# A change to a kernel

A Trainium2 kernel in Tile. Each change is traced through the code before it is run; then its result is given, and at the end why.

## The inputs

The reference program's inputs, by name, type and shape:

~~~text
x: float32 [16, 256, 256]
ctx_1024: float32 [16, 256, 256]
mask_BxS2_bk1: bool [16, 256]
L0_attn_A: float32 [64, 64]
L0_attn_Bm: float32 [256, 64]
L0_attn_W_imp: float32 [256, 64]
L0_attn_W_router: float32 [64, 256]
L0_attn_compress: float32 [64, 256, 128]
L0_attn_K: float32 [8192, 128]
L0_attn_V: float32 [8192, 256]
L0_xattn_Wq: float32 [256, 1024]
L0_xattn_Wkv: float32 [256, 2048]
L0_xattn_Wo: float32 [1024, 256]
L0_xattn_bo: float32 [256]
L0_ffn_controller: float32 [256, 32, 4]
L0_ffn_f1: float32 [256, 32, 4, 32]
L0_ffn_bias: float32 [32, 4, 32]
L0_ffn_f2: float32 [32, 4, 32, 256]
~~~

## The kernel

This version passes the check below. Parts that the changes do not touch are left out, as marked.

~~~python
# ... lines 1 to 4 stand in the diff
from concourse._compat import with_exitstack
F32 = mybir.dt.float32
FR = mybir.dt.float32r
BF = mybir.dt.bfloat16
U32 = mybir.dt.uint32
U8 = mybir.dt.uint8
AF = mybir.ActivationFunctionType
ALU = mybir.AluOpType
AX = mybir.AxisListType
PSUM = bass.MemoryType.PSUM
DRAM = bass.MemoryType.DRAM
B, S, D, T = 16, 256, 256, 4096
NT = T // 128
R, NC, NK, SD = 128, 64, 8192, 64
H, DH = 16, 64
E5 = 148.4131591025766
EM5 = 0.006737946999085467
@with_exitstack
def decoder(ctx, tc, x, xT, cT, mT, AT, BmT, WiT, WrT, comp, KT, V, Wq, Wkv, Wo, bo,
            ctl, f1, fb, f2, ident, tie, bd4, out):
    nc = tc.nc
    vec, act, pool, pe, sp = nc.vector, nc.scalar, nc.gpsimd, nc.tensor, nc.sync
    def mm3(ps, lh, ll, rh, rl, start, stop):
        pe.matmul(ps, lh, rh, start=start, stop=False)
        pe.matmul(ps, lh, rl, start=False, stop=False)
        pe.matmul(ps, ll, rh, start=False, stop=stop)
    cst = ctx.enter_context(tc.tile_pool(name="cst", bufs=1))
    dr = ctx.enter_context(tc.tile_pool(name="dr", bufs=1, space=DRAM))
    idt = cst.tile([128, 128], F32, name="idt")
    sp.dma_start(idt, ident)
    mhalf = cst.tile([128, 1], F32, name="mhalf")
# ... lines 36 to 46 stand in the diff
    itd = dr.tile([128, 128, D], F32, name="itd")
    def layernorm(dst, y, sm):
        st = sm.tile([128, 6], F32, name="ln_st", tag="ln_st")
        vec.bn_stats(st, y)
        mv = sm.tile([128, 2], F32, name="ln_mv", tag="ln_mv")
        vec.bn_aggr(mv, st)
        rs = sm.tile([128, 1], F32, name="ln_rs", tag="ln_rs")
        pool.tensor_scalar(rs, mv[:, 1:2], 1e-5, None, ALU.add)
        pool.tensor_tensor(rs, rs, mhalf, ALU.pow)
        vec.tensor_scalar(dst, y, mv[:, 0:1], rs, ALU.subtract, ALU.mult)
    def routing():
        with tc.tile_pool(name="cmp", bufs=1) as cp, ExitStack() as es:
            p1 = es.enter_context(tc.tile_pool(name="p1", bufs=1))
            pw = es.enter_context(tc.tile_pool(name="p1w", bufs=2))
            ps_c = es.enter_context(tc.tile_pool(name="ps_c", bufs=2, space=PSUM))
            ps_r = es.enter_context(tc.tile_pool(name="ps_r", bufs=2, space=PSUM))
            ps_a = es.enter_context(tc.tile_pool(name="ps_a", bufs=1, space=PSUM))
            xh = p1.tile([128, 2, T], FR, name="xh")
            xl = p1.tile([128, 2, T], FR, name="xl")
            wr = p1.tile([128, 2, 128], FR, name="wr")
            wrf = p1.tile([128, 2, 64], F32, name="wrf")
            sp.dma_start(wrf, WrT.rearrange("(c p) n -> p c n", p=128))
            Tk = p1.tile([64, 128], F32, name="T1")
            sp.dma_start(Tk[:, 0:64], AT)
            sp.dma_start(Tk[:, 64:128], AT)
            bmt = p1.tile([64, 256], F32, name="bmt")
            sp.dma_start(bmt, BmT)
            wit = p1.tile([64, 256], F32, name="wit")
            sp.dma_start(wit, WiT)
            for g in range(8):
                xf = pw.tile([128, 2, 512], F32, name="xf")
                sp.dma_start(xf, xT[:, g * 512:(g + 1) * 512].rearrange("(c p) t -> p c t", p=128))
                act.copy(xh[:, :, g * 512:(g + 1) * 512], xf)
                vec.tensor_tensor(xl[:, :, g * 512:(g + 1) * 512], xf, xh[:, :, g * 512:(g + 1) * 512], ALU.subtract)
            act.copy(wr[:, :, 0:64], wrf)
            vec.tensor_tensor(wr[:, :, 64:128], wrf, wr[:, :, 0:64], ALU.subtract)
            ch, cl = [], []
            for c in range(8):
                cf = cp.tile([128, 2048], F32, name="cf", bufs=2)
                sp.dma_start(cf, comp[:, c * 2048:(c + 1) * 2048])
                h_ = cp.tile([128, 2048], FR, name="ch", bufs=3)
                l_ = cp.tile([128, 2048], FR, name="cl", bufs=3)
                ch.append((cf, h_))
                cl.append(l_)
            def split_comp(c):
                cf, h_ = ch[c]
                act.copy(h_, cf)
                vec.tensor_tensor(cl[c], cf, h_, ALU.subtract)
            def powers(Tm, nm):
                st = p1.tile([128, 16, 64], F32, name=f"st{nm}")
                vec.tensor_copy(st[0:64, 0, :], idt[0:64, 0:64])
                vec.tensor_copy(st[64:128, 0, :], idt[64:128, 64:128])
                m = 1
                while m < 16:
                    ps = ps_c.tile([128, 512], F32, name="chain", tag="chain")
                    pe.matmul(ps[:, 0:m * 64], Tm, st[0:64, 0:m, :].rearrange("p k e -> p (k e)"), start=True, stop=True)
                    vec.tensor_copy(st[:, m:2 * m, :].rearrange("p k e -> p (k e)"), ps[:, 0:m * 64])
                    ps2 = ps_c.tile([128, 512], F32, name="chain", tag="chain")
                    pe.matmul(ps2[0:64, 0:128], st[0:64, m, :], Tm, start=True, stop=True)
# ... lines 106 to 109 left out
                return st, Tm
# ... lines 111 to 113 left out
            for dc in range(2):
                for hf in range(2):
# ... lines 116 to 119 left out
                    act.copy(W2[:, dc, hf * 8:hf * 8 + 8, 0:64], psv)
                    vec.tensor_tensor(W2[:, dc, hf * 8:hf * 8 + 8, 64:128], psv, W2[:, dc, hf * 8:hf * 8 + 8, 0:64], ALU.subtract)
            vps = ps_a.tile([128, 256], F32, name="vps")
            n = 0
            for i in range(16):
                for dc in range(2):
                    for src in (xh, xl):
# ... lines 127 to 142 left out
            for dc in range(2):
                vec.tensor_copy(hpm[:, dc, 0:976:65], hpp[:, dc, :])
                vec.tensor_tensor(hpm[:, dc, 32:1008:65], hpp[:, dc, :], hpm[:, dc, 0:976:65], ALU.subtract)
            ips = ps_a.tile([64, 256], F32, name="ips")
            n = 0
            for b in range(B):
                for dc in range(2):
                    for src in (xh, xl):
# ... lines 151 to 154 left out
            act.copy(il, ips[32:48, :])
            lg = p1.tile([16, 256], F32, name="lg")
            vec.tensor_tensor(lg, ips[0:16, :], il, ALU.add)
            nm = p1.tile([16, 1], F32, name="nm")
            vec.tensor_reduce(nm, lg, AX.X, ALU.max)
            vec.tensor_scalar(nm, nm, -1.0, None, ALU.mult)
            ss = p1.tile([16, 1], F32, name="ss")
            act.activation(il, lg, AF.Exp, bias=nm, accum_out=ss)
            vec.reciprocal(ss, ss)
            vec.tensor_scalar(il, il, ss, None, ALU.mult)
# ... lines 165 to 168 left out
            for g in range(NT // 4):
                rp = ps_r.tile([128, 4, 2, 64], F32, name="rp")
                for k in range(4):
                    t = g * 4 + k
                    n = 0
                    for dc in range(2):
                        for src in (xh, xl):
# ... lines 176 to 178 left out
                vec.tensor_reduce(er[:, g * 4:g * 4 + 4, :], rp.rearrange("p k a n -> p k n a"), AX.X, ALU.add)
            mx = p1.tile([128, NT], F32, name="mx")
            vec.tensor_reduce(mx, er, AX.X, ALU.max)
            vec.tensor_tensor(er, er, mx.unsqueeze(2).broadcast_to([128, NT, 64]), ALU.subtract)
            ed = p1.tile([128, NT, 2, 64], F32, name="ed")
            for a in range(2):
                act.activation(ed[:, :, a, :], er, AF.Exp)
            vec.tensor_reduce(mx, ed[:, :, 0, :], AX.X, ALU.add)
            vec.reciprocal(mx, mx)
            rI = p1.tile([128, 2, 16], F32, name="rI")
            vec.tensor_tensor(rI, tps, mx.rearrange("p (b h) -> p h b", h=2), ALU.mult)
            nps = ps_a.tile([128, 64], F32, name="nps", tag="hps")
            for b in range(B):
                for hf in range(2):
                    pe.matmul(nps[:, b:b + 1], ed[:, b * 2 + hf].rearrange("p a n -> p (a n)"),
                              rI[:, hf, b:b + 1], start=(hf == 0), stop=(hf == 1))
            nw = p1.tile([128, 16], F32, name="nw")
            vec.tensor_copy(nw, nps[:, 0:16])
            on = p1.tile([64, 128], F32, name="on")
            pool.memset(on, 1.0)
            sps = ps_a.tile([128, 64], F32, name="sps", tag="vps")
            pe.matmul(sps[:, 0:16], on, nw[0:64, :], start=True, stop=True)
            rn = p1.tile([128, 16], F32, name="rn")
            vec.tensor_scalar(rn, sps[:, 0:16], 1e-8, None, ALU.add)
            vec.reciprocal(rn, rn)
            vec.tensor_tensor(nw, nw, rn, ALU.mult)
            w2 = cp.tile([128, 64], FR, name="w2")
            pool.memset(w2.bitcast(F32), 0.0)
            for g in range(2):
                r = slice(g * 64, g * 64 + 64)
                vec.tensor_copy(w2[r, g * 16:g * 16 + 16], nw[r, :])
                vec.tensor_tensor(w2[r, 32 + g * 16:48 + g * 16], nw[r, :], w2[r, g * 16:g * 16 + 16], ALU.subtract)
            for hl, src in enumerate((xh, xl)):
                for dc in range(2):
                    sp.dma_start(xsp[:, hl, dc, :], src.bitcast(F32)[:, dc, :])
            es.close()
            with tc.tile_pool(name="ps_s", bufs=4, space=PSUM) as ps_s, tc.tile_pool(name="so", bufs=2) as sop:
                for c in range(8):
                    split_comp(c)
                    so = sop.tile([64, 2048], F32, name="so")
                    for k in range(4):
                        ps = ps_s.tile([64, 512], F32, name="scp")
                        pe.matmul(ps, w2, ch[c][1][:, k * 512:(k + 1) * 512], start=True, stop=False)
                        pe.matmul(ps, w2, cl[c][:, k * 512:(k + 1) * 512], start=False, stop=True)
                        if k % 2 == 0:
                            act.copy(so[:, k * 512:(k + 1) * 512], ps)
                        else:
                            vec.tensor_copy(so[:, k * 512:(k + 1) * 512], ps)
                    sp.dma_start(scd.rearrange("l c b p r -> (l c b) p r")[:, c * 16:(c + 1) * 16, :],
                                 so.rearrange("q (p r) -> q p r", r=128))
    def layer_a():
        with ExitStack() as es:
            ent = lambda **k: es.enter_context(tc.tile_pool(**k))
            kp = ent(name="a_k", bufs=1, side="right")
            KTh = kp.tile([128, NK], FR, name="KTh")
            KTl = kp.tile([128, NK], FR, name="KTl")
            wqh = kp.tile([128, 2, 1024], FR, name="wqh")
            wql = kp.tile([128, 2, 1024], FR, name="wql")
            with tc.tile_pool(name="a_l", bufs=2) as lp:
                for c in range(4):
                    kf = lp.tile([128, 2048], F32, name="kf")
                    sl = slice(c * 2048, c * 2048 + 2048)
# ... lines 241 to 247 stand in the diff
            sm = ent(name="a_sm", bufs=3)
            psS = ent(name="psS", bufs=2, space=PSUM)
            psP = ent(name="psP", bufs=4, space=PSUM)
            def stage_split(hdst, ldst, src_f):
                act.copy(hdst, src_f)
# ... lines 253 to 263 stand in the diff
                sp.dma_start(f, Wq[dc * 128:(dc + 1) * 128, o:o + 512])
# ... lines 265 to 277 stand in the diff
                for dc in range(2):
# ... lines 279 to 322 stand in the diff
                sch = tp.tile([128, 2, 128], FR, name="sch")
                scl = tp.tile([128, 2, 128], FR, name="scl")
                stage_split(sch, scl, sc[:, 0])
                ps = psP.tile([128, 512], F32, name="pj")
                for dc in range(2):
# ... lines 328 to 404 stand in the diff
            cb = ent(name="b_c", bufs=1)
            lp = ent(name="b_l", bufs=2)
# ... lines 407 to 427 stand in the diff
            vec.tensor_tensor(ctl_, fv, cth, ALU.subtract)
            bob = cb.tile([128, D], F32, name="bob")
            sp.dma_start(bob, bo.rearrange("(a d) -> a d", a=1).broadcast_to([128, D]))
            tieb = cb.tile([128, 32], F32, name="tieb")
            sp.dma_start(tieb, tie.rearrange("(a d) -> a d", a=1).broadcast_to([128, 32]))
            mu = cb.tile([128, 2, 16], U8, name="mu")
            sp.dma_start(mu, mT.rearrange("(c p) b -> p c b", p=128))
            ub = cb.tile([128, 2, 16], F32, name="ub")
            vec.tensor_copy(ub, mu)
            vec.tensor_scalar(ub, ub, E5 - EM5, EM5, ALU.mult, ALU.add)
            vts = []
            for k in range(2):
                vh = cb.tile([128, 2, H, 128], FR, name=f"vh{k}")
# ... lines 441 to 506 stand in the diff
                    sp.dma_start(x2d[b][ts_, :], y)
                    hl = op.tile([128, 2, D], FR, name="hl")
                    act.copy(hl[:, 0, :], y)
                    pool.tensor_tensor(hl[:, 1, :], y, hl[:, 0, :], ALU.subtract)
                    sp.dma_start(x2s[b][ts_], hl.bitcast(F32))
                    pt = psO.tile([128, 512], F32, name="po")
                    for dc in range(2):
                        pe.transpose(pt[:, dc * 128:(dc + 1) * 128], y[:, dc * 128:(dc + 1) * 128], idt)
                    ptv = pt[:, 0:256].rearrange("p (c t) -> p c t", c=2)
                    act.copy(x2T[0][:, :, ts_], ptv)
                    vec.tensor_tensor(x2T[1][:, :, ts_], ptv, x2T[0][:, :, ts_], ALU.subtract)
# ... lines 518 to 530 stand in the diff
            cf = ent(name="f_c", bufs=1)
            dp = ent(name="f_d", bufs=2)
            wk = ent(name="f_w", bufs=2)
            sm = ent(name="f_sm", bufs=3)
            psD = ent(name="psD", bufs=2, space=PSUM)
            psI = ent(name="psI", bufs=2, space=PSUM)
            psN = ent(name="psN", bufs=2, space=PSUM)
            psT = ent(name="psT", bufs=2, space=PSUM)
            m4 = cf.tile([128, 4], F32, name="m4")
            sp.dma_start(m4, bd4)
            fbt = cf.tile([128, 32], F32, name="fbt")
            sp.dma_start(fbt, fb)
            pn = cf.tile([128, NT, 128], BF, name="pn")
            for b in range(B):
                pm = wk.tile([128, 256], F32, name="pm")
                sp.dma_start(pm, pmd[b])
                for tt in range(2):
                    ps = psT.tile([128, 512], F32, name="pt")
                    pe.transpose(ps[:, 0:128], pm[:, tt * 128:(tt + 1) * 128], idt)
                    act.copy(pn[:, b * 2 + tt, :], ps[:, 0:128])
            for hf in range(2):
                dsp = dp.tile([128, 2, 64, 128], F32, name="dsp")
                for t in range(NT):
                    xs = wk.tile([128, 2, D], FR, name="xs", bufs=3)
                    sp.dma_start(xs.bitcast(F32), x2s[t // 2][(t % 2) * 128:(t % 2) * 128 + 128])
                    bdt = wk.tile([128, 4, 64], FR, name="bdt")
                    vec.tensor_tensor(bdt, pn[:, t, hf * 64:hf * 64 + 64].unsqueeze(1).broadcast_to([128, 4, 64]),
                                      m4.unsqueeze(2).broadcast_to([128, 4, 64]), ALU.mult)
                    ps = psD.tile([128, 2, 256], F32, name="pd")
                    for dc in range(2):
                        for hl in range(2):
                            pe.matmul(ps[:, dc, :], xs[:, hl, dc * 128:(dc + 1) * 128], bdt.rearrange("p g e -> p (g e)"),
                                      start=(hl == 0), stop=(hl == 1))
                    src = ps.rearrange("p c (g e) -> p c e g", g=4)
                    if t % 2 == 0:
                        act.copy(dsp[:, :, :, t * 4:t * 4 + 4], src)
                    else:
                        vec.tensor_copy(dsp[:, :, :, t * 4:t * 4 + 4], src)
                for k in range(16):
                    kb = hf * 16 + k
                    f1t = wk.tile([128, 2, 128], F32, name="f1t", bufs=3)
                    sp.dma_start(f1t, f1[:, kb * 128:(kb + 1) * 128].rearrange("(c p) n -> p c n", p=128))
                    f2f = wk.tile([128, D], F32, name="f2f", bufs=3)
                    sp.dma_start(f2f, f2[kb * 128:(kb + 1) * 128, :])
                    f2h = wk.tile([128, D], FR, name="f2h")
                    f2l = wk.tile([128, D], FR, name="f2l")
                    act.copy(f2h, f2f)
                    pool.tensor_tensor(f2l, f2f, f2h, ALU.subtract)
                    ps = psI.tile([128, 128], F32, name="pi")
                    for e in range(4):
                        for dc in range(2):
                            pe.matmul(ps[e * 32:(e + 1) * 32, :], f1t[:, dc, e * 32:(e + 1) * 32],
                                      dsp[:, dc, k * 4 + e, :], start=(dc == 0), stop=(dc == 1),
                                      tile_position=(0, e * 32))
# ... lines 585 to 589 left out
                    pool.tensor_tensor(il, inn, ih, ALU.subtract)
                    bh = wk.tile([128, 4, 128], FR, name="bh")
                    bl = wk.tile([128, 4, 128], FR, name="bl")
                    for eng, dst, src in ((vec, bh, ih), (pool, bl, il)):
                        eng.tensor_tensor(dst, src.unsqueeze(1).broadcast_to([128, 4, 128]),
                                          m4.unsqueeze(2).broadcast_to([128, 4, 128]), ALU.mult)
                    it = wk.tile([128, 4, D], F32, name="it")
                    for e2 in range(2):
                        pq = psN.tile([128, 2, 256], F32, name="pn")
                        for e in range(2):
                            mm3(pq[:, e, :], bh[:, e2 * 2 + e, :], bl[:, e2 * 2 + e, :], f2h, f2l, True, True)
                        if e2 == 0:
                            act.copy(it[:, 0:2, :], pq)
# ... lines 603 to 605 left out
            for t in range(NT):
                pm = wk.tile([128, 128], F32, name="pm2", bufs=3)
                sp.dma_start(pm, pmd[t // 2][:, (t % 2) * 128:(t % 2) * 128 + 128])
                ii = wk.tile([128, 4, D], F32, name="ii", bufs=3)
                sp.dma_start(ii, itd[t * 4:(t + 1) * 4].rearrange("g e d -> e g d"))
                x2 = wk.tile([128, D], F32, name="x2", bufs=3)
# ... lines 612 to 616 left out
                y = wk.tile([128, D], F32, name="y", bufs=3)
                vec.tensor_tensor(y, ps[:, 0:256], x2, ALU.add)
                layernorm(y, y, sm)
# ... lines 620 to 624 left out
def kernel(x, ctx_1024, mask_BxS2_bk1, L0_attn_A, L0_attn_Bm, L0_attn_W_imp, L0_attn_W_router, L0_attn_compress,
           L0_attn_K, L0_attn_V, L0_xattn_Wq, L0_xattn_Wkv, L0_xattn_Wo, L0_xattn_bo, L0_ffn_controller,
           L0_ffn_f1, L0_ffn_bias, L0_ffn_f2):
    import numpy as np
    import concourse.bacc as bacc
    from concourse.bass_utils import run_bass_kernel_spmd
    a = lambda v: np.asarray(v)
    x2 = a(x).reshape(T, D)
    host = {
        "x": x2,
        "xT": x2.T,
        "cT": a(ctx_1024).reshape(T, D).T,
# ... lines 637 to 646 left out
        "Wo": a(L0_xattn_Wo),
        "bo": a(L0_xattn_bo),
        "ctl": a(L0_ffn_controller).reshape(D, 128),
        "f1": a(L0_ffn_f1).reshape(D, 4096),
        "fb": a(L0_ffn_bias).reshape(32, 128).T,
        "f2": a(L0_ffn_f2).reshape(4096, D),
# ... lines 653 to 658 left out
    for name, v in host.items():
        v = np.ascontiguousarray(v)
        arrays[f"in_{name}_dram"] = v
        args.append(nc.dram_tensor(f"in_{name}_dram", v.shape, mybir.dt.from_np(v.dtype), kind="ExternalInput").ap())
    args.append(nc.dram_tensor("out_0_dram", (T, D), F32, kind="ExternalOutput").ap())
# ... lines 664 to 666 left out
    return r.results[0]["out_0_dram"].reshape(B, S, D)
~~~

## The check

Each version is built for the chip and then run in the instruction-level simulator with its race detector on. The run must end, and the outputs must be finite and agree with the reference within bounds. A version can fail by a data race, a semaphore race, a deadlock, NaN or inf, wrong values, a read of memory that it has not written, or a refusal by the build. The simulator fills memory that was never written with NaN and refuses most reads of bytes that still belong to an earlier tile. Tile gives a tile its slot at its first write; tiles of one tag take their slots in the order in which the code first writes them, while other ready work may be reordered; a deadlock over slots is found when the kernel is built.

## Change 1, to the kernel above

~~~diff
--- before.py
+++ after.py
@@ -1,4 +1,5 @@
 from contextlib import ExitStack
+from functools import partial
 import concourse.bass as bass
 import concourse.tile as tile
 from concourse import mybir
@@ -36,11 +37,13 @@
     pool.memset(mhalf, -0.5)
     xsp = dr.tile([128, 2, 2, T], F32, name="xsp")
     scd = dr.tile([2, 2, B, 128, 128], F32, name="scd")
-    wks = dr.tile([2, 128, 2, 2048], F32, name="wks")
+    wks = dr.tile([128, 2, 2, 2048], F32, name="wks")
     x1d = [dr.tile([256, D], F32, name=f"x1d{b}") for b in range(B)]
-    qsd = [dr.tile([2, 64, H, S], F32, name=f"qsd{b}") for b in range(B)]
-    ksd = [dr.tile([2, 64, H, 512], F32, name=f"ksd{p}") for p in range(B // 2)]
+    qsd = [dr.tile([2, 8, 128, S], F32, name=f"qsd{b}") for b in range(B)]
+    ksd = [dr.tile([2, 8, 128, 512], F32, name=f"ksd{p}") for p in range(B // 2)]
     vsd = [dr.tile([2, 512, 1024], F32, name=f"vsd{p}") for p in range(B // 2)]
+    zd = [dr.tile([2048], F32, name=f"zd{m}") for m in range(2 * B)]
+    rd = [dr.tile([2048], F32, name=f"rd{m}") for m in range(2 * B)]
     x2d = [dr.tile([256, D], F32, name=f"x2d{b}") for b in range(B)]
     x2s = [dr.tile([256, 2, D], F32, name=f"x2s{b}") for b in range(B)]
     pmd = [dr.tile([128, 256], F32, name=f"pmd{b}") for b in range(B)]
@@ -241,7 +244,7 @@
                     sp.dma_start(kf, KT[:, sl])
                     act.copy(KTh[:, sl], kf)
                     vec.tensor_tensor(KTl[:, sl], kf, KTh[:, sl], ALU.subtract)
-            sp_ = ent(name="a_s", bufs=2)
+            ssp = ent(name="a_s", bufs=2)
             wp = ent(name="a_w", bufs=2)
             gp = ent(name="a_g", bufs=8)
             tp = ent(name="a_t", bufs=1)
@@ -253,11 +256,10 @@
                 pool.tensor_tensor(ldst, src_f, hdst, ALU.subtract)
             def evac_split(ps):
                 f = tp.tile([128, 512], F32, name="sf", bufs=2)
-                h_ = tp.tile([128, 512], FR, name="sh", bufs=2)
-                l_ = tp.tile([128, 512], FR, name="sl", bufs=2)
+                t = tp.tile([128, 2, 512], FR, name="st", bufs=2)
                 act.copy(f, ps)
-                stage_split(h_, l_, f)
-                return h_, l_
+                stage_split(t[:, 0, :], t[:, 1, :], f)
+                return t.bitcast(F32)
             for c in range(4):
                 f = tp.tile([128, 512], F32, name="sf", bufs=2)
                 dc, o = c // 2, (c % 2) * 512
@@ -265,13 +267,12 @@
                 stage_split(wqh[:, dc, o:o + 512], wql[:, dc, o:o + 512], f)
             for c in range(8):
                 f = tp.tile([128, 512], F32, name="sf", bufs=2)
-                h_ = tp.tile([128, 512], FR, name="sh", bufs=2)
-                l_ = tp.tile([128, 512], FR, name="sl", bufs=2)
+                t = tp.tile([128, 2, 512], FR, name="st", bufs=2)
                 dc, o = c // 4, (c % 4) * 512
                 sp.dma_start(f, Wkv[dc * 128:(dc + 1) * 128, o:o + 512])
-                stage_split(h_, l_, f)
-                sp.dma_start(wks[0, :, dc, o:o + 512], h_.bitcast(F32))
-                sp.dma_start(wks[1, :, dc, o:o + 512], l_.bitcast(F32))
+                stage_split(t[:, 0, :], t[:, 1, :], f)
+                sp.dma_start(wks[:, :, dc, o:o + 512], t.bitcast(F32))
+            cts = [None]
             def load_pair(p):
                 cth = tp.tile([128, 2, 512], FR, name="cth")
                 ctl_ = tp.tile([128, 2, 512], FR, name="ctl")
@@ -279,44 +280,35 @@
                     f = tp.tile([128, 512], F32, name="sf", bufs=2)
                     sp.dma_start(f, cT[dc * 128:(dc + 1) * 128, p * 512:(p + 1) * 512])
                     stage_split(cth[:, dc, :], ctl_[:, dc, :], f)
-                return cth, ctl_
-            def kv_units(p, cts):
-                cth, ctl_ = cts
-                units = []
-                def k_unit(c):
-                    w = wp.tile([128, 2, 2, 128], FR, name="kw")
+                cts[0] = cth, ctl_
+            def k_unit(p, c):
+                cth, ctl_ = cts[0]
+                w = wp.tile([128, 2, 2, 128], FR, name="kw")
+                sp.dma_start(w.bitcast(F32), wks[:, :, :, c * 128:(c + 1) * 128])
+                ps = psP.tile([128, 512], F32, name="pj")
+                for dc in range(2):
+                    mm3(ps, w[:, 0, dc, :], w[:, 1, dc, :], cth[:, dc, :], ctl_[:, dc, :], dc == 0, dc == 1)
+                sp.dma_start(ksd[p][:, c].rearrange("l q s -> q l s"), evac_split(ps))
+            def v_unit(p, c):
+                cth, ctl_ = cts[0]
+                w = wp.tile([128, 2, 2, 256], FR, name="vw")
+                sp.dma_start(w.bitcast(F32), wks[:, :, :, 1024 + c * 256:1280 + c * 256])
+                for tt in range(2):
+                    ps = psP.tile([128, 512], F32, name="pj")
+                    for k in range(2):
+                        tk = slice(tt * 256 + k * 128, tt * 256 + k * 128 + 128)
+                        for dc in range(2):
+                            mm3(ps[:, k * 256:(k + 1) * 256], cth[:, dc, tk], ctl_[:, dc, tk],
+                                w[:, 0, dc, :], w[:, 1, dc, :], dc == 0, dc == 1)
+                    t = evac_split(ps).rearrange("q l (k n) -> q l k n", k=2)
                     for hl in range(2):
-                        sp.dma_start(w.bitcast(F32)[:, hl], wks[hl, :, :, c * 128:(c + 1) * 128])
-                    ps = psP.tile([128, 512], F32, name="pj")
-                    for dc in range(2):
-                        mm3(ps, w[:, 0, dc, :], w[:, 1, dc, :], cth[:, dc, :], ctl_[:, dc, :], dc == 0, dc == 1)
-                    for hl, t in enumerate(evac_split(ps)):
-                        for hp in range(2):
-                            sp.dma_start(ksd[p][hl, :, 2 * c + hp, :], t.bitcast(F32)[hp * 64:(hp + 1) * 64, :])
-                def v_unit(c):
-                    w = wp.tile([128, 2, 2, 256], FR, name="vw")
-                    for hl in range(2):
-                        sp.dma_start(w.bitcast(F32)[:, hl], wks[hl, :, :, 1024 + c * 256:1280 + c * 256])
-                    for tt in range(2):
-                        ps = psP.tile([128, 512], F32, name="pj")
-                        for k in range(2):
-                            tk = slice(tt * 256 + k * 128, tt * 256 + k * 128 + 128)
-                            for dc in range(2):
-                                mm3(ps[:, k * 256:(k + 1) * 256], cth[:, dc, tk], ctl_[:, dc, tk],
-                                    w[:, 0, dc, :], w[:, 1, dc, :], dc == 0, dc == 1)
-                        for hl, t in enumerate(evac_split(ps)):
-                            sp.dma_start(
-                                vsd[p][hl, tt * 256:(tt + 1) * 256, c * 256:(c + 1) * 256].rearrange("(k q) n -> q k n", q=128),
-                                t.bitcast(F32).rearrange("q (k n) -> q k n", k=2))
-                for c in range(8):
-                    units.append(lambda c=c: k_unit(c))
-                    if c % 2:
-                        units.append(lambda c=c: v_unit(c // 2))
-                return units
+                        sp.dma_start(
+                            vsd[p][hl, tt * 256:(tt + 1) * 256, c * 256:(c + 1) * 256].rearrange("(k q) n -> q k n", q=128),
+                            t[:, hl])
             def make_q(b):
                 xb = tp.tile([128, 2, 2, 256], FR, name="xb")
                 sp.dma_start(xb.bitcast(F32), xsp[:, :, :, b * 256:(b + 1) * 256])
-                sc = tp.tile([128, 512], F32, name="sf", bufs=2).rearrange("p (l c r) -> p l c r", l=2, c=2)
+                sc = tp.tile([128, 512], F32, name="sc").rearrange("p (l c r) -> p l c r", l=2, c=2)
                 for hl in range(2):
                     sp.dma_start(sc[:, hl], scd[hl, :, b].rearrange("c p r -> p c r"))
                 pool.tensor_tensor(sc[:, 0], sc[:, 0], sc[:, 1], ALU.add)
@@ -328,77 +320,102 @@
                     mm3(ps[:, 0:256], sch[:, dc, :], scl[:, dc, :], xb[:, 0, dc, :], xb[:, 1, dc, :], dc == 0, dc == 1)
                 qh = tp.tile([128, 256], FR, name="qh", bufs=2)
                 ql = tp.tile([128, 256], FR, name="ql", bufs=2)
-                qf = tp.tile([128, 512], F32, name="sf", bufs=2)[:, 0:256]
-                act.copy(qf, ps[:, 0:256])
-                stage_split(qh, ql, qf)
-                return qh, ql
+                qf = sc[:, 1]
+                act.copy(qf, ps[:, 0:256].rearrange("p (c r) -> p c r", c=2))
+                stage_split(qh.rearrange("p (c r) -> p c r", c=2), ql.rearrange("p (c r) -> p c r", c=2), qf)
+                qs[b] = qh, ql
             sqr = 1.0 / (float(R) ** 0.5)
-            def retrieve(b, tt, q, x1T):
-                qh, ql = q
-                tk = slice(tt * 128, tt * 128 + 128)
-                xn = tp.tile([128, D], F32, name="xn", bufs=2)
-                sp.dma_start(xn, x[b * 256 + tt * 128:b * 256 + tt * 128 + 128, :])
-                s = sp_.tile([128, NK], F32, name="s")
-                for c in range(NK // 1024):
-                    ps = psS.tile([128, 1024], F32, name="ss")
-                    for k in range(2):
-                        o = slice(c * 1024 + k * 512, c * 1024 + k * 512 + 512)
-                        mm3(ps[:, k * 512:(k + 1) * 512], qh[:, tk], ql[:, tk], KTh[:, o], KTl[:, o], True, True)
-                    act.copy(s[:, c * 1024:(c + 1) * 1024], ps)
+            qs, s_, x1T, g_, y_ = {}, {}, {}, {}, {}
+            def score_chunk(n, c):
+                qh, ql = qs[n // 2]
+                tk = slice((n % 2) * 128, (n % 2) * 128 + 128)
+                if c == 0:
+                    s_[n] = ssp.tile([128, NK], F32, name="s")
+                ps = psS.tile([128, 1024], F32, name="ss")
+                for k in range(2):
+                    o = slice(c * 1024 + k * 512, c * 1024 + k * 512 + 512)
+                    mm3(ps[:, k * 512:(k + 1) * 512], qh[:, tk], ql[:, tk], KTh[:, o], KTl[:, o], True, True)
+                act.copy(s_[n][:, c * 1024:(c + 1) * 1024], ps)
+            def topk(n):
+                s = s_.pop(n)
                 m8 = sm.tile([128, 8], F32, name="m8")
                 i8 = sm.tile([128, 8], U32, name="i8")
                 vec.max(m8, s)
-                vec.max_index(i8, m8, s)
                 nm = sm.tile([128, 1], F32, name="nm")
                 vec.tensor_scalar(nm, m8[:, 0:1], -sqr, None, ALU.mult)
+                vec.max_index(i8, m8, s)
                 w = sm.tile([128, 8], F32, name="w")
                 sw = sm.tile([128, 1], F32, name="sw")
                 act.activation(w, m8, AF.Exp, bias=nm, scale=sqr, accum_out=sw)
                 vec.reciprocal(sw, sw)
                 vec.tensor_scalar(w, w, sw, None, ALU.mult)
-                y = tp.tile([128, D], F32, name="y", bufs=2)
+                gs = []
                 for k in range(8):
                     g = gp.tile([128, D], F32, name="g")
                     pool.indirect_dma_start(out=g, out_offset=None, in_=V,
                                             in_offset=bass.IndirectOffsetOnAxis(ap=i8[:, k:k + 1], axis=0))
-                    act.activation(g, g, AF.Copy, scale=w[:, k:k + 1])
-                    pool.tensor_tensor(y, xn if k == 0 else y, g, ALU.add)
+                    gs.append(g)
+                g_[n] = gs, w
+            def combine(n):
+                gs, w = g_.pop(n)
+                y = tp.tile([128, D], F32, name="y", bufs=2)
+                sp.dma_start(y, x[n * 128:n * 128 + 128, :])
+                for k in range(8):
+                    act.activation(gs[k], gs[k], AF.Copy, scale=w[:, k:k + 1])
+                    pool.tensor_tensor(y, y, gs[k], ALU.add)
                 layernorm(y, y, sm)
-                sp.dma_start(x1d[b][tt * 128:(tt + 1) * 128, :], y)
+                y_[n] = y
+            def finish(n):
+                b, tt = n // 2, n % 2
+                tk = slice(tt * 128, tt * 128 + 128)
+                y = y_.pop(n)
+                sp.dma_start(x1d[b][tk, :], y)
+                if tt == 0:
+                    x1T[b] = [tp.tile([128, 2, 256], FR, name="x1Th"), tp.tile([128, 2, 256], FR, name="x1Tl")]
                 ps = psP.tile([128, 512], F32, name="pj")
                 for dc in range(2):
                     pe.transpose(ps[:, dc * 128:(dc + 1) * 128], y[:, dc * 128:(dc + 1) * 128], idt)
-                f = tp.tile([128, 2, 128], F32, name="x1f", bufs=2)
+                f = tp.tile([128, 2, 128], F32, name="x1f")
                 act.copy(f, ps[:, 0:256].rearrange("p (c t) -> p c t", c=2))
-                stage_split(x1T[0][:, :, tk], x1T[1][:, :, tk], f)
-            def q_unit(b, x1T, c):
+                stage_split(x1T[b][0][:, :, tk], x1T[b][1][:, :, tk], f)
+            def q_unit(b, c):
                 ps = psP.tile([128, 512], F32, name="pj")
+                xh, xl = x1T[b]
                 for k in range(2):
                     m = slice((2 * c + k) * 128, (2 * c + k) * 128 + 128)
                     for dc in range(2):
                         mm3(ps[:, k * 256:(k + 1) * 256], wqh[:, dc, m], wql[:, dc, m],
-                            x1T[0][:, dc, :], x1T[1][:, dc, :], dc == 0, dc == 1)
-                for hl, t in enumerate(evac_split(ps)):
-                    for hp in range(2):
-                        sp.dma_start(
-                            qsd[b][hl, :].rearrange("d (c hp) s -> hp d c s", hp=2)[hp, :, 2 * c:2 * c + 2, :],
-                            t.bitcast(F32)[hp * 64:(hp + 1) * 64, :].rearrange("d (c s) -> d c s", c=2))
-            q = make_q(0)
-            units = []
-            for b in range(B):
-                if b % 2 == 0:
-                    units = kv_units(b // 2, load_pair(b // 2))
-                x1T = [tp.tile([128, 2, 256], FR, name="x1Th"), tp.tile([128, 2, 256], FR, name="x1Tl")]
-                qn = None
-                for tt in range(2):
-                    retrieve(b, tt, q, x1T)
-                    if tt == 0 and b + 1 < B:
-                        qn = make_q(b + 1)
-                    for u in units[(b % 2) * 6 + tt * 3:(b % 2) * 6 + tt * 3 + 3]:
-                        u()
-                for c in range(4):
-                    q_unit(b, x1T, c)
-                q = qn
+                            xh[:, dc, :], xl[:, dc, :], dc == 0, dc == 1)
+                t = evac_split(ps).rearrange("q l (c s) -> q l c s", c=2)
+                for hl in range(2):
+                    sp.dma_start(qsd[b][hl, 2 * c:2 * c + 2].rearrange("c q s -> q c s"), t[:, hl])
+            make_q(0)
+            for c in range(8):
+                score_chunk(0, c)
+            N = 2 * B
+            for n in range(N + 4):
+                fill = []
+                if n < N:
+                    topk(n)
+                    if n % 4 == 0:
+                        load_pair(n // 4)
+                    p, r = n // 4, n % 4
+                    fill += [partial(k_unit, p, 2 * r), partial(k_unit, p, 2 * r + 1), partial(v_unit, p, r)]
+                    if n % 2 == 0 and n // 2 + 1 < B:
+                        fill.insert(0, partial(make_q, n // 2 + 1))
+                if 0 <= n - 2 < N:
+                    fill.insert(0, partial(finish, n - 2))
+                if n >= 4:
+                    fill += [partial(q_unit, (n - 4) // 2, (n % 2) * 2 + k) for k in range(2)]
+                for c in range(8):
+                    if n + 1 < N:
+                        score_chunk(n + 1, c)
+                    if fill:
+                        fill.pop(0)()
+                    if c == 4 and 0 <= n - 1 < N:
+                        combine(n - 1)
+                while fill:
+                    fill.pop(0)()
     def layer_b():
         with ExitStack() as es:
             ent = lambda **k: es.enter_context(tc.tile_pool(**k))
@@ -407,21 +424,20 @@
             ep = ent(name="b_e", bufs=3)
             op = ent(name="b_o", bufs=2)
             sm = ent(name="b_sm", bufs=3)
-            psE = ent(name="psE", bufs=3, space=PSUM)
+            psE = ent(name="psE", bufs=4, space=PSUM)
             psA = ent(name="psA", bufs=2, space=PSUM)
             psO = ent(name="psO", bufs=2, space=PSUM)
             woh = cb.tile([128, 8, 256], FR, name="woh")
             wol = cb.tile([128, 8, 256], FR, name="wol")
-            for c in range(4):
-                f = ep.tile([128, 512], F32, name="e")
-                sp.dma_start(f.rearrange("p (c n) -> p c n", c=2),
-                             Wo[c * 256:(c + 1) * 256, :].rearrange("(c p) n -> p c n", p=128))
-                fv = f.rearrange("p (c n) -> p c n", c=2)
-                act.copy(woh[:, 2 * c:2 * c + 2, :], fv)
-                vec.tensor_tensor(wol[:, 2 * c:2 * c + 2, :], fv, woh[:, 2 * c:2 * c + 2, :], ALU.subtract)
+            for c in range(2):
+                f = ep.tile([128, 1024], F32, name="e", bufs=2)
+                fv = f.rearrange("p (c n) -> p c n", c=4)
+                sp.dma_start(fv, Wo[c * 512:(c + 1) * 512, :].rearrange("(c p) n -> p c n", p=128))
+                act.copy(woh[:, 4 * c:4 * c + 4, :], fv)
+                vec.tensor_tensor(wol[:, 4 * c:4 * c + 4, :], fv, woh[:, 4 * c:4 * c + 4, :], ALU.subtract)
             cth = cb.tile([128, 2, 128], FR, name="cth")
             ctl_ = cb.tile([128, 2, 128], FR, name="ctl")
-            f = ep.tile([128, 512], F32, name="e")
+            f = ep.tile([128, 1024], F32, name="e", bufs=2)
             fv = f[:, 0:256].rearrange("p (c n) -> p c n", c=2)
             sp.dma_start(fv, ctl.rearrange("(c p) n -> p c n", p=128))
             act.copy(cth, fv)
@@ -441,66 +457,99 @@
                 vl = cb.tile([128, 2, 1024], FR, name=f"vl{k}")
                 pool.memset(vh.bitcast(F32)[:, :, :, 64:128], 1.0)
                 vts.append((vh, vl))
-            for b in range(B):
+            qk, uz_, o_, x1_ = {}, {}, {}, {}
+            def load_half(m):
+                b, g = m // 2, m % 2
                 p, o = b // 2, (b % 2) * 256
+                q1 = lp.tile([128, 4, 2, 256], FR, name="q1")
+                k1 = lp.tile([128, 4, 2, 256], FR, name="k1")
+                k2 = lp.tile([128, 4, 256], FR, name="k2")
+                cs = slice(g * 4, g * 4 + 4)
+                for half in range(2):
+                    hs = slice(half * 64, half * 64 + 64)
+                    for hp in range(2):
+                        sp.dma_start(q1.bitcast(F32)[hs, :, hp, :],
+                                     qsd[b][half ^ hp, cs, hp * 64:hp * 64 + 64, :].rearrange("c d s -> d c s"))
+                        sp.dma_start(k1.bitcast(F32)[hs, :, hp, :],
+                                     ksd[p][0, cs, hp * 64:hp * 64 + 64, o:o + 256].rearrange("c d s -> d c s"))
+                sp.dma_start(k2.bitcast(F32), ksd[p][1, cs, :, o:o + 256].rearrange("c q s -> q c s"))
+                qk[m] = q1, k1, k2
+                if g == 0:
+                    vh, vl = vts[b % 2]
+                    for jc in range(2):
+                        sp.dma_start(vh.bitcast(F32)[:, jc, :, 0:64],
+                                     vsd[p][0, o + jc * 128:o + jc * 128 + 128, :].rearrange("j (h e) -> j h e", e=64))
+                    sp.dma_start(vl.bitcast(F32), vsd[p][1, o:o + 256, :].rearrange("(c j) n -> j c n", j=128))
+                    x1 = op.tile([128, 2, D], F32, name="x1")
+                    sp.dma_start(x1, x1d[b].rearrange("(c p) d -> p c d", p=128))
+                    pool.tensor_tensor(x1, x1, bob.unsqueeze(1).broadcast_to([128, 2, D]), ALU.add)
+                    x1_[b] = x1
+            def scores(m, pr):
+                b = m // 2
+                q1, k1, k2 = qk[m]
+                e = ep.tile([128, 1024], F32, name="e", bufs=2)
+                pss = [psE.tile([128, 2, 256], F32, name=f"sps{a}", bufs=2) for a in range(2)]
+                for jc in range(2):
+                    j = slice(jc * 128, jc * 128 + 128)
+                    for hp in range(2):
+                        pe.matmul(pss[hp][:, jc, :], k1[:, pr, hp, j], q1[:, pr, hp, :], start=True, stop=False)
+                    for hp in range(2):
+                        hs = slice(hp * 64, hp * 64 + 64)
+                        pe.matmul(pss[hp][:, jc, :], k2[hs, pr, j], q1[hs, pr, hp, :], start=False, stop=True)
+                for hp in range(2):
+                    act.activation(e.rearrange("p (c a s) -> p a c s", c=2, a=2)[:, hp], pss[hp], AF.Exp, scale=DH ** -0.5)
+                for jc in range(2):
+                    w = e[:, jc * 512:(jc + 1) * 512]
+                    vec.tensor_scalar(w, w, ub[:, jc, b:b + 1], EM5, ALU.min, ALU.max)
+                eh = ep.tile([128, 1024], FR, name="eh")
+                vec.tensor_copy(eh, e)
+                el = ep.tile([128, 1024], FR, name="el")
+                pool.tensor_tensor(el, e, eh, ALU.subtract)
+                return eh, el
+            def weigh(m, pr, eh, el):
+                b = m // 2
                 vh, vl = vts[b % 2]
-                for jc in range(2):
-                    sp.dma_start(vh.bitcast(F32)[:, jc, :, 0:64],
-                                 vsd[p][0, o + jc * 128:o + jc * 128 + 128, :].rearrange("j (h e) -> j h e", e=64))
-                sp.dma_start(vl.bitcast(F32), vsd[p][1, o:o + 256, :].rearrange("(c j) n -> j c n", j=128))
-                x1 = op.tile([128, 2, D], F32, name="x1")
-                sp.dma_start(x1, x1d[b].rearrange("(c p) d -> p c d", p=128))
-                pool.tensor_tensor(x1, x1, bob.unsqueeze(1).broadcast_to([128, 2, D]), ALU.add)
-                oh = op.tile([128, 8, 256], FR, name="oh")
-                ol = op.tile([128, 8, 256], FR, name="ol")
-                for g in range(4):
-                    q1 = lp.tile([128, 4, 256], FR, name="q1")
-                    k1 = lp.tile([128, 4, 256], FR, name="k1")
-                    k2 = lp.tile([64, 4, 256], FR, name="k2")
-                    hs = slice(g * 4, g * 4 + 4)
-                    sp.dma_start(q1.bitcast(F32), qsd[b][:, :, hs, :].rearrange("l d h s -> (l d) h s"))
-                    sp.dma_start(k1.bitcast(F32)[0:64], ksd[p][0, :, hs, o:o + 256])
-                    sp.dma_start(k1.bitcast(F32)[64:128], ksd[p][0, :, hs, o:o + 256])
-                    sp.dma_start(k2.bitcast(F32), ksd[p][1, :, hs, o:o + 256])
-                    for pr in range(2):
-                        av = psA.tile([128, 2, 256], F32, name="av")
-                        for k in range(2):
-                            hl, h = pr * 2 + k, g * 4 + pr * 2 + k
-                            sps = psE.tile([128, 512], F32, name="sps")
-                            for jc in range(2):
-                                j = slice(jc * 128, jc * 128 + 128)
-                                w = sps[:, jc * 256:(jc + 1) * 256]
-                                pe.matmul(w, k1[:, hl, j], q1[:, hl, :], start=True, stop=False)
-                                pe.matmul(w, k2[:, hl, j], q1[0:64, hl, :], start=False, stop=True)
-                            e = ep.tile([128, 512], F32, name="e")
-                            act.activation(e, sps, AF.Exp, scale=DH ** -0.5)
-                            for jc in range(2):
-                                w = e[:, jc * 256:(jc + 1) * 256]
-                                vec.tensor_scalar(w, w, ub[:, jc, b:b + 1], EM5, ALU.min, ALU.max)
-                            eh = ep.tile([128, 512], FR, name="eh")
-                            vec.tensor_copy(eh, e)
-                            el = ep.tile([128, 512], FR, name="el")
-                            pool.tensor_tensor(el, e, eh, ALU.subtract)
-                            for jc in range(2):
-                                js = slice(jc * 256, jc * 256 + 256)
-                                pe.matmul(av[:, k, :], vh[:, jc, h, :], eh[:, js], start=(jc == 0), stop=False)
-                                pe.matmul(av[0:64, k, :], vl[:, jc, h * 64:h * 64 + 64], eh[:, js],
-                                          start=False, stop=False)
-                                pe.matmul(av[:, k, :], vh[:, jc, h, :], el[:, js], start=False, stop=(jc == 1))
-                        rz = ep.tile([64, 2, 256], F32, name="rz")
-                        vec.reciprocal(rz, av[64:128, :, :])
-                        of = ep.tile([128, 256], F32, name="of")
-                        for k in range(2):
-                            vec.tensor_tensor(of[k * 64:(k + 1) * 64, :], av[0:64, k, :], rz[:, k, :], ALU.mult)
-                        c = g * 2 + pr
-                        act.copy(oh[:, c, :], of)
-                        vec.tensor_tensor(ol[:, c, :], of, oh[:, c, :], ALU.subtract)
-                x2T = [op.tile([128, 2, 256], FR, name="x2Th"), op.tile([128, 2, 256], FR, name="x2Tl")]
+                if pr == 0:
+                    uz_[m] = op.tile([128, 4, 512], F32, name="uz")
+                av = psA.tile([128, 512], F32, name="av")
+                for hp in range(2):
+                    h = (m % 2) * 8 + pr * 2 + hp
+                    w = slice(hp * 256, hp * 256 + 256)
+                    for jc in range(2):
+                        js = slice(jc * 512 + hp * 256, jc * 512 + hp * 256 + 256)
+                        pe.matmul(av[:, w], vh[:, jc, h, :], eh[:, js], start=(jc == 0), stop=False)
+                        pe.matmul(av[0:64, w], vl[:, jc, h * 64:h * 64 + 64], eh[:, js], start=False, stop=False)
+                        pe.matmul(av[:, w], vh[:, jc, h, :], el[:, js], start=False, stop=(jc == 1))
+                act.copy(uz_[m][:, pr, :], av)
+                if pr == 3:
+                    sp.dma_start(zd[m].rearrange("(a n) -> a n", a=1), uz_[m][64:65].rearrange("p c n -> p (c n)"))
+                    z = sm.tile([128, 16], F32, name="z")
+                    sp.dma_start(z, zd[m].rearrange("(p n) -> p n", p=128))
+                    vec.reciprocal(z, z)
+                    sp.dma_start(rd[m].rearrange("(p n) -> p n", p=128), z)
+            def norm(m):
+                rz = op.tile([64, 4, 512], F32, name="rz", bufs=1)
+                sp.dma_start(rz.rearrange("p c n -> p (c n)"), rd[m].rearrange("(a n) -> a n", a=1).broadcast_to([64, 2048]))
+                uz = uz_.pop(m)
+                oh = op.tile([128, 4, 256], FR, name="oh", bufs=3)
+                ol = op.tile([128, 4, 256], FR, name="ol", bufs=3)
+                of = op.tile([128, 4, 256], F32, name="of", bufs=1)
+                for hp in range(2):
+                    w = slice(hp * 256, hp * 256 + 256)
+                    vec.tensor_tensor(of[hp * 64:(hp + 1) * 64], uz[0:64, :, w], rz[:, :, w], ALU.mult)
+                act.copy(oh, of)
+                pool.tensor_tensor(ol, of, oh, ALU.subtract)
+                o_[m] = oh, ol
+            def tail(b):
+                x1 = x1_.pop(b)
+                halves = [o_.pop(2 * b), o_.pop(2 * b + 1)]
+                x2T = [op.tile([128, 2, 256], FR, name="x2Th", bufs=1), op.tile([128, 2, 256], FR, name="x2Tl", bufs=1)]
                 for qt in range(2):
                     ts_ = slice(qt * 128, qt * 128 + 128)
                     ps = psO.tile([128, 512], F32, name="po")
                     for c in range(8):
-                        mm3(ps[:, 0:256], oh[:, c, ts_], ol[:, c, ts_], woh[:, c, :], wol[:, c, :], c == 0, c == 7)
+                        oh, ol = halves[c // 4]
+                        mm3(ps[:, 0:256], oh[:, c % 4, ts_], ol[:, c % 4, ts_], woh[:, c, :], wol[:, c, :], c == 0, c == 7)
                     y = op.tile([128, D], F32, name="y")
                     vec.tensor_tensor(y, ps[:, 0:256], x1[:, qt, :], ALU.add)
                     layernorm(y, y, sm)
@@ -518,13 +567,28 @@
                 ps = psO.tile([128, 512], F32, name="po")
                 for dc in range(2):
                     mm3(ps[:, 0:256], cth[:, dc, :], ctl_[:, dc, :], x2T[0][:, dc, :], x2T[1][:, dc, :], dc == 0, dc == 1)
-                lg = op.tile([128, 8, 32], F32, name="lg")
+                lg = op.tile([128, 8, 32], F32, name="lg", bufs=1)
                 vec.tensor_tensor(lg, ps[:, 0:256].rearrange("p (g t) -> p g t", t=32),
                                   tieb.unsqueeze(1).broadcast_to([128, 8, 32]), ALU.add)
                 gm = sm.tile([128, 8], F32, name="gm")
                 vec.tensor_reduce(gm, lg, AX.X, ALU.max)
                 vec.tensor_tensor(lg, lg, gm.unsqueeze(2).broadcast_to([128, 8, 32]), ALU.is_equal)
                 sp.dma_start(pmd[b], lg.rearrange("p g t -> p (g t)"))
+            M = 2 * B
+            pend = []
+            load_half(0)
+            for m in range(M + 2):
+                if m + 1 < M:
+                    load_half(m + 1)
+                for pr in range(4):
+                    if m < M:
+                        pend.append((m, pr) + scores(m, pr))
+                    if len(pend) > 2 or (m >= M and pend):
+                        weigh(*pend.pop(0))
+                    if pr == 2 and 0 <= m - 1 < M:
+                        norm(m - 1)
+                    if pr == 0 and m >= 3 and m % 2 == 1:
+                        tail((m - 3) // 2)
     def layer_f():
         with ExitStack() as es:
             ent = lambda **k: es.enter_context(tc.tile_pool(**k))
~~~

### Trace

1. The diff in order.
- Import of `partial`.
- DRAM: `wks` is partition-major, `qsd`/`ksd` become [2,8,128,·], and `zd`/`rd` are 32 vectors of 2048 each.
- Layer A: pool renamed `ssp`. `sh`/`sl` merge into `st` [128,2,512]. `cts[0]` holds the pair. `k_unit`/`v_unit` are reshaped. `make_q` gets its own tag `sc`. `retrieve` splits into `score_chunk`, `topk`, `combine`, `finish`, and a new loop runs over n.
- Layer B: `psE` has tags `sps0`/`sps1`. `e`, `eh`, `el` are 1024 wide. `load_half`, `scores`, `weigh`, `norm`, `tail` are pipelined over m. The denominator travels through DRAM.

2. DRAM layouts. `wks[:, :, dc, o:o + 512]` is [128,2,512], like `t`. The load `wks[:, :, :, c * 128:...]` is [128,2,2,128] in order (l, dc), which `w[:, 0, dc, :]` expects. K chunk c holds heads 2c and 2c+1 on rows 0-63 and 64-127; `ksd[p][:, c]` stores [128,2,512]. In `q_unit`, column block k is chunk 2c+k, stored at `2 * c:2 * c + 2`. All indices agree.

3. Layer A order, first trips. `make_q(0)` and eight chunks give s_[0]. n=0: `topk(0)`, `load_pair(0)`, fill = make_q(1), k0, k1, v0; chunks build s_[1]. n=1: chunks of tile 2 need qs[1], made at n=0; `combine(0)` at c=4. n=2: `finish(0)`. n=4: q_unit(0, 0 and 1); n=5: q_unit(0, 2 and 3), after finish(1) at n=3. Last: combine(31) at n=32, finish(31) at n=33, q_unit(15, 2 and 3) at n=35. Every dictionary key exists before its use.

4. Does `g` with 8 slots deadlock? `topk(n)` writes eight new `g` before the code reaches `combine(n-1)`, the last reader of the old eight. The combine needs w[n-1] (tag of 3), y and the old gathers, none of which depends on the new gathers. `y` has 2 slots: y[n-3] is read by finish(n-3) in trip n-1. Ready work may pass a blocked first write, so each combine step frees one slot. The graph has no cycle.

5. `x1Th`/`x1Tl` have one slot. At n=2b+4, `finish(2b+2)` writes x1T[b+1], while q_unit(b, 2 and 3) come at n=2b+5. That write waits, and so holds the one `x1f`. `finish(2b+3)` at n=2b+5 transposes into a `pj` bank and then waits for `x1f`, holding that bank. `pj` has 4 banks, so q_unit(b,2) and (b,3) still find some; their `sf` and `st` wait on nothing in finish. They complete, x1T[b] is freed, and the chain resumes. This is a stall without a cycle.

6. Other layer A tags. `s`: s[n-1] is released by topk(n-1) before s[n+1] is written. `qh`: qs[b-1] is last read in trip 2b-2. `cth`: all units of a pair are popped before the next `load_pair`. `qf = sc[:, 1]` is overwritten only after the add that read it. PSUM: 2 x 2 banks plus 4 gives 8. SBUF `a_t` loses `xn` (2 KiB) and one `x1f` (1 KiB) and gains `sc` (2 KiB): smaller than the passing sum.

7. Score arithmetic. For hp=0, `half ^ hp` puts q high on rows 0-63 and low on 64-127; for hp=1 low is below and high above. `k1` is high in both halves, giving kh·(qh+ql). `k2[hs]` with `q1[hs, pr, hp, :]` pairs k low of head hp with q high: rows 0-63 for hp=0, 64-127 for hp=1. Both operands start on the same partition.

8. Do the two row tiles meet in one bank? The Trainium skill's PSUM page says writes of different row tiles of one tiling mode to one bank and quadrant collide. The row-0 matmul writes `pss[0]` and the row-64 one `pss[1]`, each tile 2 KiB, one bank. Within a bank the other matmul is full height, sharing rows with the half one. Tags keep each bank to its own hp. For each bank, jc=0 ends before jc=1's start clears bits. In `av`, hp=0 closes before hp=1 opens. Banks: 4+2+2 = 8.

9. The pend queue. (0,0), (0,1), (0,2) are scored, then weigh(0,0): three `eh`/`el` live, three slots. weigh(m,3) comes at (m+1,1), norm(m) at (m+1,2), where weigh(m+1,0) has just taken the second `uz`. At m=32, pr 0 and 1 drain the last two and norm(31) follows; at m=33 tail(15) runs. `oh` has 3 slots: norm(2) comes after tail(0) at m=3. vh of b-2 is last read at m=2b-2, and load_half(2b) writes at m=2b-1.

10. `x1` with two slots: load_half(4) at m=3 writes x1_[2] before tail(0) is reached. tail(0) needs only x1_[0], halves 0 and 1, and its own tags; scores do not read x1. No cycle here either.

11. Normalising. Columns of `uz` are pr*512 + hp*256 + s. Row 64 is the sum from the ones columns, written by `av[:, w]` with both `eh` and `el`. It goes flat to `zd`, is read as [128,16], inverted, written flat to `rd` and broadcast to 64 rows in the same order. The multiply reads `uz[0:64]` and `rz` from partition 0 both, so the quadrant hazard does not arise, and writes rows hp*64. `oh[:, c % 4]` from `halves[c // 4]` matches the rows of `woh`. No engine reads PSUM from GpSimd: `el`, `ol` and `stage_split` use SBUF.

12. Layer B space, bytes per partition. `cb`: 16384 + 2048 + 1024 + 288 + 49152 = 68896. `lp`: 16384 + 16384 + 8192 = 40960. `ep`: 8192 + 12288 + 12288 = 32768. `op`: x1 4096, uz 16384, rz 8192, oh/ol 24576, of 4096, x2T 4096, y 2048, hl 4096, lg 1024 = 68608. `b_sm`: 576; `cst`: 544. Total 212352. The Trainium skill's SBUF page gives about 208 KiB usable, about 212,800. It fits by about 480 bytes with 32-byte padding, a thin margin.

13. One remaining point: `dr.tile([2048])` is one-dimensional. It is DRAM, where `bo` is likewise a 1-D access reshaped with `"(a d) -> a d"`; whether the pool accepts the shape is not shown by a printed line.

14. Weighing. Values, keys, banks and slot order close. The riskiest new access is the half-height matmul at row 64 into PSUM, closed by `pss = [psE.tile([128, 2, 256], F32, name=f"sps{a}", bufs=2) for a in range(2)]`, which separates the banks. Remaining risks are the margin of about 480 bytes and the slot inversions on `g`, `x1Th` and `x1`. The forecast is a pass.

Verdict before the run: it passes the check (chance of passing: 77 in 100).

### Result

The version passed the check.

## Why change 1 passed

A near version failed with a data race:

~~~text
PsumBankConflict: PSUM bank conflict (core 0): PE WRITE(sps_9757) and the earlier PE WRITE(sps_9757) both use PSUM bank 0, partitions 0-31, and nothing orders them: the earlier instruction is PE instruction #4014 and engine PE is only synchronized with PE instructions through #4009. PSUM collision: two Tensor Engine matmuls from different row tiles (stationary operands at SBUF partitions 0 and 64, tiling mode 64x128) write the same PSUM bank quadrant (partitions 0-127 and 0-127) without ordering. The PE array runs different row tiles of one tiling mode concurrently; on trn2 this is NRT error 1004 (PSUM_COLLISION) at 4 or more fp32 columns per matmul and silently wrong sums at 1-2 columns.
[cut]
~~~

From that version to this one:

~~~diff
--- before.py
+++ after.py
@@ -489,14 +489,16 @@
                 q1, k1, k2 = qk[m]
                 e = ep.tile([128, 1024], F32, name="e", bufs=2)
+                pss = [psE.tile([128, 2, 256], F32, name=f"sps{a}", bufs=2) for a in range(2)]
                 for jc in range(2):
                     j = slice(jc * 128, jc * 128 + 128)
-                    ps = psE.tile([128, 512], F32, name="sps")
                     for hp in range(2):
-                        w = ps[:, hp * 256:(hp + 1) * 256]
+                        pe.matmul(pss[hp][:, jc, :], k1[:, pr, hp, j], q1[:, pr, hp, :], start=True, stop=False)
+                    for hp in range(2):
                         hs = slice(hp * 64, hp * 64 + 64)
-                        pe.matmul(w, k1[:, pr, hp, j], q1[:, pr, hp, :], start=True, stop=False)
-                        pe.matmul(w, k2[hs, pr, j], q1[hs, pr, hp, :], start=False, stop=True)
+                        pe.matmul(pss[hp][:, jc, :], k2[hs, pr, j], q1[hs, pr, hp, :], start=False, stop=True)
+                for hp in range(2):
+                    act.activation(e.rearrange("p (c a s) -> p a c s", c=2, a=2)[:, hp], pss[hp], AF.Exp, scale=DH ** -0.5)
+                for jc in range(2):
                     w = e[:, jc * 512:(jc + 1) * 512]
-                    act.activation(w, ps, AF.Exp, scale=DH ** -0.5)
                     vec.tensor_scalar(w, w, ub[:, jc, b:b + 1], EM5, ALU.min, ALU.max)
                 eh = ep.tile([128, 1024], FR, name="eh")
~~~

The riskiest access is the half-height matmul `k2[hs, pr, j]`, whose stationary operand starts at partition 0 for hp=0 and at 64 for hp=1. Two PE row tiles of one tiling mode writing one PSUM bank and quadrant without ordering collide. The message states this, and so does the Trainium skill's PSUM page, which leaves the synchronising to software.

The line that keeps it right is `pss = [psE.tile([128, 2, 256], F32, name=f"sps{a}", bufs=2) for a in range(2)]`. Each tile is 2048 bytes per partition, one bank, and each hp has its own tag, so a bank only ever takes one of the two row tiles.

The near version put both heads in one `ps`, split by columns with `w = ps[:, hp * 256:(hp + 1) * 256]`. Its message names `sps`, bank 0 and stationary partitions 0 and 64. The full-height `k1` matmuls also start at partition 0, but the message gives tiling mode 64x128, and in that tile only the `k2[hs, pr, j]` matmuls are 64 rows high, so the pair is the hp=0 and hp=1 `k2` writes; which `jc` is not printed. Disjoint columns did not help, because the rule goes by bank and quadrant.

The layout before the change used `k2 = lp.tile([64, 4, 256], FR, name="k2")` with `q1[0:64, hl, :]`, so every half-height score matmul sat at row 0.

The trace in hindsight. The forecast was right. Step 8 decided it: it names the row-tile rule, gives each hp its own bank and counts 4+2+2 = 8 banks, which recounts correctly. Step 12 recounts to 68896 + 40960 + 32768 + 68608 + 576 + 544 = 212352 bytes, about 480 under the roughly 212,800 usable. The pass settles that the build accepts this space and the one-dimensional `zd` and `rd` of step 13. It also settles that the slot inversions on `g`, `x1Th` and `x1` in steps 4, 5 and 10 do not deadlock; those steps leaned on ready work being reordered. Step 14 names the access that failed in the near version. Chip behaviour is not run.

To carry over. When a change moves a half-height matmul operand to start partition 64 beside one at 0, check that the two row tiles, in one tiling mode, never write the same PSUM bank and quadrant without ordering; separate columns of one tile are not enough.
